# A change to a kernel

A Trainium2 kernel in raw Bass. Each change is traced through the code before it is run; then its result is given, and at the end why.

## The inputs

From the reference program:

~~~python
kernel_name = 'mk_xattn_seq_d1_seqx_r4_1eb0af'
~~~

The reference program's inputs, by name, type and shape:

~~~text
x: float32 [16, 128, 320]
ctx_768: float32 [16, 128, 192]
L0_xattn_Wq: float32 [320, 320]
L0_xattn_Wk: float32 [192, 320]
L0_xattn_Wv: float32 [192, 320]
L0_xattn_Wq_ca: float32 [4, 320]
L0_xattn_Wk_ca: float32 [192, 320]
L0_xattn_Wv_ca: float32 [192, 320]
L0_xattn_Wout: float32 [320, 320]
L0_xattn_b_out: float32 [320]
~~~

## The kernel

This version passes the check below. Parts that the changes do not touch are left out, as marked.

~~~python
from contextlib import ExitStack
import concourse.bass as bass
from concourse import mybir
F32 = mybir.dt.float32
F32R = mybir.dt.float32r
BF16 = mybir.dt.bfloat16
U32 = mybir.dt.uint32
ACT = mybir.ActivationFunctionType
ALU = mybir.AluOpType
AX = mybir.AxisListType
B, S, HID = 16, 128, 320
CAD, T = 192, 4
HEADS = 8
D = HID // HEADS
SCALE = float(D) ** -0.5
KEYS = S - T
PAIRS = B // 2
KC = 3 * D
NC = 3
PAD = KC * NC
HT = HEADS * T
XP = 128
XC = 3
CP = 2
QC = 2 * KC
KL = HID - QC
M_ROW = 96
QW = QC + M_ROW + HT
Q_CHUNKS = [slice(0, KC), slice(KC, QC), slice(QC, QW)]
# ... lines 30 to 35 stand in the diff
X_PASSES = [(0, 0, 0), (3, 0, 0), (0, 1, 0), (1, 0, 1), (4, 0, 1), (1, 1, 1), (2, 0, 2), (2, 1, 2)]
C_PASSES = [(0, 0, 0), (2, 0, 0), (0, 1, 0), (1, 0, 1), (1, 1, 1)]
BIAS_ROW = 96
X_SPLIT = 1 + XC
CTX_SPLIT = 1 + CP
P3_PART = [0, 0, 1, 1]
VW_PART = [0, 1, 0, 1]
class At:
    def __init__(self, j, a, b, kind):
        self.j, self.a, self.b, self.kind = j, a, b, kind
        self.par = b % 2
    def lin(self, per, off=0):
        if self.a == 0:
            return per * self.b + off
        return self.j * (per * self.a) + (per * self.b + off)
    def half(self, per, off=0):
        if self.a == 0:
            return per * (self.b // 2) + off
        return self.j * per + (per * (self.b // 2) + off)
    def next(self):
        return At(self.j, self.a, self.b + 1, "next")
class Ring:
    def __init__(self, prologue, first, mid, last, epilogue):
        self.lists = dict(prologue=prologue, first=first, mid=mid, last=last, epilogue=epilogue)
    def no(self, at, name):
        n = {k: len(v) for k, v in self.lists.items()}
        if at == "prologue":
            k = self.lists["prologue"].index(name)
            return k, k % 2
        if at == "epilogue":
            k = n["prologue"] + n["first"] + (PAIRS - 2) * n["mid"] + n["last"]
            k += self.lists["epilogue"].index(name)
            return k, k % 2
        k = self.lists[at.kind].index(name)
        if at.kind == "first":
            k += n["prologue"]
            return k, k % 2
        k += n["prologue"] + n["first"] - n["mid"]
        return at.lin(n["mid"], k), (n["mid"] * at.b + k) % 2
    def ago(self, at, name):
        if at.kind == "first":
            return self.no("prologue", name)
        mid, back = self.lists["mid"], len(self.lists["mid"]) - self.lists["mid"].index(name)
        assert mid[-back:] == self.lists["first"][-back:]
        start = len(self.lists["prologue"]) + len(self.lists["first"]) - len(mid)
        return at.lin(len(mid), start - back), (len(mid) * at.b + start - back) % 2
LATE_D = [["v2T"], ["VW0", "VW1"], ["VW2", "VW3"], ["CA1"]]
def of_a(end, front):
    return end * ["P3T"] + front * ["QM", "QT01", "MT", "XG", "V0", "V1"]
def of_d(late, end, front):
    return (end * ["hsT0"] + ["PV0"] + late * LATE_D[0] + end * ["out0"]
# ... lines 87 to 95 stand in the diff
    with ExitStack() as stack:
        def sb(name, shape, dt=F32):
            return stack.enter_context(nc.sbuf_tensor(name, shape, dt))
        def ps(name, dt=F32):
            return stack.enter_context(nc.psum_tensor(name, [128, 512], dt))
        def sem(name):
            return stack.enter_context(nc.semaphore(name))
        wq = sb("wq", [XP, XC, QW])
# ... lines 104 to 107 left out
        wk = raw_kv[:, 0:CP * HID].rearrange("p (c n) -> p c n", c=CP)
# ... lines 109 to 112 left out
        wout = sb("wout", [XP, XC, HID])
        out_sb = wout[:].rearrange("p c n -> p (c n)")[:, 0:2 * HID].rearrange("p (b n) -> p b n", b=2)
        started = sb("started", [XP, 2])
        wk_ca = sb("wk_ca", [CAD // 2, 2, PAD])
        wv_ca = sb("wv_ca", [CAD // 2, 2, PAD])
        wout_heads = sb("wout_heads", [KC, NC, HID])
        wq_r = sb("wq_r", [XP, 2 * XC - 1, QW], F32R)
        wk_r = sb("wk_r", [XP, 2 * CP - 1, HID], F32R)
        wv_r = sb("wv_r", [XP, 2 * CP - 1, HID], F32R)
        wout_r = sb("wout_r", [XP, 2 * XC - 1, HID], F32R)
# ... lines 123 to 125 left out
        hmask = sb("hmask", [KC, NC, HEADS, T])
# ... lines 127 to 132 left out
        ca_now = sb("ca_now", [128, 2, 4, S], BF16)
        ca_less = sb("ca_less", [128, 4, S], BF16)
        k2_blocks = sb("k2_blocks", [KC, NC, B, 3 * T])
        v2_blocks = sb("v2_blocks", [KC, NC, B, HT])
        g_blocks = sb("g_blocks", [KC, NC, B, 3, HT])
        vw_parts = [sb(f"vw_part{i}", [128, B // 4, HID], F32R) for i in range(2)]
        vw_stack = sb("vw_stack", [128, B, HID], F32R)
# ... lines 140 to 148 left out
        q_stack = [sb(f"q_stack{i}", [KC, HEADS, 2 * S], F32R) for i in range(2)]
        k_stack = [sb(f"k_stack{i}", [KC, HEADS, 2 * KEYS], F32R) for i in range(2)]
# ... lines 151 to 167 left out
        probs3 = sb("probs3", [S, 2, 4, HT], F32R)
        probs3T = sb("probs3T", [128, 2, S], F32R)
        scores = [ps("scores0"), ps("scores1")]
        turned = [ps("turned0"), ps("turned1")]
        bank_a = [ps("bank_a0"), ps("bank_a1")]
        bank_d = [ps("bank_d0"), ps("bank_d1")]
        loaded_own = sem("loaded_own")
        loaded_wq = sem("loaded_wq")
# ... lines 176 to 182 stand in the diff
        loaded_wv = sem("loaded_wv")
        loaded_x = [sem("loaded_x0"), sem("loaded_x1")]
        loaded_xT = sem("loaded_xT")
# ... lines 186 to 196 left out
        q_low = sem("q_low")
# ... lines 198 to 202 left out
        hidden_turned = sem("hidden_turned")
        hidden_low = sem("hidden_low")
        last_turned = sem("last_turned")
# ... lines 206 to 212 stand in the diff
        d_drained = sem("d_drained")
        scored = sem("scored")
        maxed = sem("maxed")
# ... lines 216 to 230 left out
        vw_stacked = [sem("vw_stacked0"), sem("vw_stacked1")]
        def g_out(masked, src, r):
            for c in range(NC):
                heads = 3 if c < 2 else 2
                for j in range(3 if r < 2 else 2):
                    last = masked(g_blocks[:, r, :, j, 3 * T * c:3 * T * c + heads * T],
                                  src[0:KC, c * B * 3 * T:c * B * 3 * T + B * heads * T]
                                      .rearrange("p (b n) -> p b n", b=B), hmask[:, 0, j, 0:1])
            return last
# ... lines 240 to 249 left out
        def _(sp):
            def load_x(row, par):
                sp.dma_start(x_sb[:, par], x[bass.ds(row, 2)].rearrange("b s h -> s b h")) \
                    .then_inc(loaded_x[par], 16)
# ... lines 254 to 261 left out
            def load_xh(pair):
                sp.dma_start(x_h[:].rearrange("p c n -> p (c n)"),
                             x_heads[bass.ds(pair, 1)].rearrange("o p n -> (o p) n")) \
                    .then_inc(loaded_xh, 16)
            def store(b, row):
                sp.dma_start(out[bass.ds(row, 1)].rearrange("b s h -> (b s) h"), out_sb[:, b, :]) \
                    .then_inc(out_free[b], 16)
            def stack_heads(parts, slots, stack_sb, done):
                for slot, part in enumerate(slots):
# ... lines 271 to 287 stand in the diff
            load_x(2, 1)
            sp.wait_ge(x_split, X_SPLIT)
            load_xT(1)
            sp.wait_ge(ctx_split, CTX_SPLIT)
            load_ctx(1)
            sp.wait_ge(q_low, 2)
            stack_heads(q_parts, Q_SLOTS, q_stack[0], q_stacked)
            sp.wait_ge(d_drained, RING_D.no("prologue", "KT01")[0] + 1)
            stack_heads(k_parts, K_SLOTS, k_stack[0], k_stacked)
            sp.wait_ge(a_filled, RING_A.no("prologue", "XG")[0] + 1)
# ... lines 298 to 300 left out
            def body(at):
# ... lines 302 to 316 left out
                if not first:
                    for b in range(2):
                        sp.wait_ge(d_drained, out_made[b])
                        store(b, before[b])
                    if more:
                        load_x(row, 1 - at.par)
                if more and ahead:
                    sp.wait_ge(x_split, x_done)
                    load_xT(pair)
                    sp.wait_ge(ctx_split, ctx_done)
                    load_ctx(pair)
                if more:
                    sp.wait_ge(d_drained, k_made)
# ... lines 330 to 346 stand in the diff
            body(At(0, 0, PAIRS - 3, "mid"))
            body(At(0, 0, PAIRS - 2, "mid"))
            body(At(0, 0, PAIRS - 1, "last"))
            for b in range(2):
                sp.wait_ge(d_drained, RING_D.no("epilogue", f"out{b}")[0] + 1)
                store(b, B - 2 + b)
            for b in range(2):
                sp.wait_ge(out_free[b], 16 * (PAIRS + 1))
        @block.gpsimd
        def _(pool):
# ... lines 357 to 368 left out
            gp.memset(xg[:, :, :, HT:HT + 1], 1.0).then_inc(made, 1)
            gp.memset(v_sb[:, :, :, :, D:D + 1], 1.0).then_inc(made, 1)
            for b in range(2):
                gp.memset(started[:, b:b + 1], 0.0).then_inc(out_free[b], 16)
            def split(src, rest, parts, base, done):
                gp.tensor_tensor(parts[:, 0, :], src, zeros[:, 0:2 * HT], ALU.add).then_inc(done, 1)
                pool.wait_ge(done, base + 1)
                gp.tensor_tensor(rest[:, :], src, parts[:, 0, :], ALU.subtract).then_inc(done, 1)
                pool.wait_ge(done, base + 2)
                gp.tensor_tensor(parts[:, 1, :], rest[:, :], zeros[:, 0:2 * HT], ALU.add) \
                    .then_inc(done, 1)
                pool.wait_ge(done, base + 3)
            def low_half(src, parts, chunks, done):
                for c in range(chunks):
                    gp.tensor_tensor(parts[1][:, c, :], src[:, c, :], parts[0][:, c, :],
                                     ALU.subtract).then_inc(done, 1)
# ... lines 385 to 392 left out
            def stack_m(at):
                base = at.lin(9, 9)
                pool.wait_ge(a_drained, RING_A.no(at, "MT")[0] + 1)
# ... lines 396 to 405 left out
            def low_weight(w, parts, full, n):
                pool.wait_ge(w_high, n)
                gp.tensor_tensor(parts[:, full + 1:], w[:, 0:full], parts[:, 0:full], ALU.subtract) \
                    .then_inc(w_parts, 1)
                pool.wait_ge(w_parts, 2 * n - 1)
                gp.tensor_tensor(parts[64:XP, full], w[64:XP, full], parts[64:XP, full],
                                 ALU.subtract).then_inc(w_parts, 1)
# ... lines 413 to 426 stand in the diff
                    low_x(at)
                    stack_m(at)
                pool.wait_ge(d_drained, RING_D.no(at, "PV2")[0] + 1)
                twice(0)
                if at.kind == "last":
                    pool.wait_ge(d_drained, RING_D.no(at, "PV3")[0] + 1)
# ... lines 433 to 435 left out
        def _(act):
            def copy(dst, src, scale=1.0):
                return nc.scalar.activation(dst, src, ACT.Copy, scale=scale)
            def piece(at, name):
                n, bank = RING_A.no(at, name)
                act.wait_ge(a_filled, n + 1)
                return bank_a[bank]
            act.dma_start(wq[:], Wq).then_inc(loaded_wq, 16)
            act.dma_start(hmask[:].rearrange("p c h t -> p (c h t)"), masks_in) \
                .then_inc(loaded_own, 16)
            act.dma_start(wqT[0:KC], WqT).then_inc(loaded_wqT, 16)
            act.wait_ge(loaded_xT, 16)
            copy(xT_r[0][:], xT[:]).then_inc(x_split, 1)
            act.wait_ge(loaded_wq, 16)
            copy(wq_r[:, 0:XC], wq[:]).then_inc(wq_split, 1)
            act.wait_ge(loaded_ctx, 16)
# ... lines 452 to 471 stand in the diff
                if name == "MT":
                    ins = copy(m[:, :].rearrange("k (b n) -> k b n", b=2),
                               src[:, 0:2 * XP].rearrange("k (b n) -> k b n", b=2)[:, :, M_ROW:])
                elif name == "XG":
                    ins = copy(xg[:, :, :, 0:HT],
                               src.rearrange("k (b h n) -> k b h n", b=2, h=HEADS))
                else:
                    if at != "prologue":
                        act.wait_ge(q_stacked, at.lin(STACK, STACK))
                    if name == "QT01":
                        ins = copy(q_parts[0][:, 0:2, :],
                                   src[0:KC, :].rearrange("p (c n) -> p c n", c=2), SCALE)
                    else:
                        copy(qm_last[:, :], src[:, 0:2 * S], SCALE)
                        ins = copy(q_parts[0][0:KL, 2, :], src[0:KL, 0:2 * S], SCALE)
                ins.then_inc(a_drained, 1)
            def high_keys(at, name):
                n, bank = RING_D.no(at, name)
                act.wait_ge(d_filled, n + 1)
                if at != "prologue":
                    act.wait_ge(k_stacked, at.lin(STACK, STACK))
                if name == "KT2":
                    ins = copy(k_parts[0][0:KL, 2, :], bank_d[bank][0:KL, 0:2 * KEYS])
                else:
                    ins = copy(k_parts[0][:, 0:2, :], bank_d[bank][0:KC, 0:4 * KEYS]
                               .rearrange("p (c n) -> p c n", c=2))
                ins.then_inc(k_high, 1)
            def values(src, par, b):
                copy(v_sb[0:KEYS, par, b, :, 0:D],
                     src[0:KEYS, 0:HID].rearrange("k (h d) -> k h d", h=HEADS)).then_inc(a_drained, 1)
            def values_before(at, b):
                n, bank = RING_A.ago(at, f"V{b}")
                act.wait_ge(a_filled, n + 1)
                values(bank_a[bank], at.par, b)
            def high_x(at):
                act.wait_ge(a_filled, RING_A.ago(at, "QT01")[0] + 1)
                act.wait_ge(loaded_xT, at.lin(16, 32))
                copy(xT_r[0][:], xT[:]).then_inc(x_split, 1)
            def high_ctx(at):
                act.wait_ge(a_filled, RING_A.ago(at, "V1")[0] + 1)
                act.wait_ge(loaded_ctx, at.lin(16, 32))
                copy(ctxT_r[0][:], ctxT[:]).then_inc(ctx_split, 1)
            def high_hidden(at, b):
                if b == 0:
                    n, bank = RING_D.no(at, "hsT0")
                    act.wait_ge(d_filled, n + 1)
# ... lines 518 to 529 left out
            def exps(n, keys):
                for half in range(2):
                    act.wait_ge(maxed, n * 2 + (half + 1))
                    for h in range(4 * half, 4 * half + 4):
                        k = h % 4
                        last = nc.scalar.activation(
                            probs[:, h, 0:keys], scores[half][:, k * keys:(k + 1) * keys], ACT.Exp,
                            bias=neg_max[:, h:h + 1])
                    last.then_inc(exped, 1)
            def turned_copy(n, keys):
                for half in range(2):
                    act.wait_ge(turned_full, n * 2 + (half + 1))
# ... lines 542 to 561 stand in the diff
                nc.scalar.activation(exp3[:], less3[:], ACT.Exp, scale=SCALE).then_inc(exp3_made, 1)
            def copy_probs3(at):
                src = piece(at, "P3T")
                copy(probs3T[:, :, :], src[:, 0:2 * S].rearrange("p (b n) -> p b n", b=2)) \
                    .then_inc(a_drained, 1)
            def body(at):
                more, first = at.kind != "last", at.kind == "first"
                if first:
                    exps_turned(unit(at, 0))
                if more:
                    high_x(at)
                if not first:
                    values_before(at, 0)
# ... lines 575 to 583 stand in the diff
                if more:
                    high_keys(at, "KT2")
                exps_turned(unit(at, 1))
                exps(unit(at, 2), KEYS)
                if more:
                    high_keys(at, "KT01")
                    front(at, "QM")
                    front(at, "QT01")
# ... lines 592 to 609 left out
        def _(dve):
            v = nc.vector
            def copy(dst, src):
                return v.tensor_copy(dst, src)
            def piece(at, name):
                n, bank = RING_D.no(at, name)
                dve.wait_ge(d_filled, n + 1)
                return bank_d[bank]
# ... lines 618 to 629 left out
            def low_x():
                dve.wait_ge(x_split, 1)
                v.tensor_tensor(xT_r[1][:], xT[:], xT_r[0][:], ALU.subtract).then_inc(x_split, XC)
            def stack_ca():
# ... lines 634 to 642 left out
                for slot, part in enumerate(CA_PART):
                    dst = ca_stack[:, :, :, T * slot:T * slot + T]
                    wide = [t.rearrange("q (b t) -> q b t", t=T).unsqueeze(2)
                            .broadcast_to([S, B, 4, T])
                            for t in (ca_parts[:, 0, :], ca_parts[:, 1, :], ca_rest[:, :])]
                    if part == 2:
                        v.tensor_tensor(dst, wide[2], wide[1], ALU.subtract).then_inc(ca_split, 1)
                    else:
                        v.tensor_copy(dst, wide[part]).then_inc(ca_split, 1)
# ... lines 652 to 657 stand in the diff
                    copy(ca_now[rows, :, j, :], ca_rows[rows, bass.ds(row, 2), :])
            def late(at, step):
                for name in LATE_D[step]:
                    src = piece(at, name)
                    if name == "v2T":
                        for c in range(NC):
                            rows = KC if c < NC - 1 else BIAS_ROW
                            ins = v.tensor_tensor(
# ... lines 666 to 671 left out
                    elif name == "CA1":
                        ins = ca_rows_out(src, 1)
                    else:
                        n = int(name[2])
                        copy(vw_parts[0][:, n, :], src[:, 0:HID]).then_inc(vw_high, 1)
                        dve.wait_ge(vw_high, n + 1)
                        ins = v.tensor_tensor(vw_parts[1][:, n, :], src[:, 0:HID],
                                              vw_parts[0][:, n, :], ALU.subtract)
                    ins.then_inc(d_drained, 1)
            def low_q(at, name):
                n, bank = RING_A.no(at, name)
                dve.wait_ge(a_drained, n + 1)
                c = slice(0, 2) if name == "QT01" else slice(2, 3)
                rows = KC if name == "QT01" else KL
                v.scalar_tensor_tensor(q_parts[1][0:rows, c, :],
                                       bank_a[bank][0:rows, 0:(c.stop - c.start) * 2 * S]
                                       .rearrange("p (c n) -> p c n", n=2 * S), SCALE,
                                       q_parts[0][0:rows, c, :], ALU.mult, ALU.subtract) \
                    .then_inc(q_low, 1)
            def front(at, name):
                src = piece(at, name)
                if name in ("KT01", "KT2"):
                    dve.wait_ge(k_high, (1 if name == "KT2" else 2) if at == "prologue"
                                else at.lin(2, 3 if name == "KT2" else 4))
                    if name == "KT01":
                        ins = v.tensor_tensor(k_parts[1][:, 0:2, :], src[0:KC, 0:4 * KEYS]
                                              .rearrange("p (c n) -> p c n", c=2),
                                              k_parts[0][:, 0:2, :], ALU.subtract)
                    else:
                        ins = v.tensor_tensor(k_parts[1][0:KL, 2, :], src[0:KL, 0:2 * KEYS],
                                              k_parts[0][0:KL, 2, :], ALU.subtract)
                else:
                    ins = copy(m_rows[:, :, :, :],
                               src[:, 0:2 * S].bitcast(BF16)
                                   .rearrange("p (b g n) -> p b g n", b=2, g=2))
                ins.then_inc(d_drained, 1)
# ... lines 708 to 713 left out
            def split_max(at, b):
                done, base = at.lin(8, 4 * b), at.lin(2, b)
                part = ca_stack[:, bass.ds(base, 1), :, MAX_COL:MAX_COL + 6] \
# ... lines 717 to 720 left out
                copy(part[:, :, :, :, 0], whole).then_inc(max_split, 1)
                dve.wait_ge(max_split, done + 1)
                v.tensor_tensor(rest, whole, part[:, :, :, :, 0], ALU.subtract) \
                    .then_inc(max_split, 1)
                dve.wait_ge(max_split, done + 2)
                copy(part[:, :, :, :, 1], rest).then_inc(max_split, 1)
                dve.wait_ge(max_split, done + 3)
                v.tensor_tensor(part[:, :, :, :, 2], rest, part[:, :, :, :, 1], ALU.subtract) \
                    .then_inc(max_split, 1)
            def place(at, b):
                dve.wait_ge(stack_turned, at.lin(2, b + 1))
                src = scores[0].bitcast(BF16)
                for j in range(4):
                    rows = slice(32 * j, 32 * j + 32)
                    last = copy(ca_less[rows, j, :], src[rows, 0:S])
                last.then_inc(placed, 1)
            def norm(at, k):
                n = unit(at, k)
                if k < 2:
                    src = piece(at, f"PV{k}")[:, 0:HEADS * (HT + 1)] \
                        .rearrange("q (h n) -> q h n", h=HEADS)
                    v.reciprocal(recip[:, k, :], src[:, :, HT]).then_inc(inverted, 1)
                    dve.wait_ge(inverted, n + 1)
                    v.tensor_tensor(by_head[:, k], src[:, :, 0:HT],
                                    recip[:, k, :].unsqueeze(2).broadcast_to([S, HEADS, HT]),
                                    ALU.mult).then_inc(d_drained, 1)
                    return
                src = piece(at, f"PV{k}")[:, 0:HEADS * (D + 1)].rearrange("q (h n) -> q h n", h=HEADS)
                v.reciprocal(recip[:, k % 2, :], src[:, :, D]).then_inc(inverted, 1)
                dve.wait_ge(inverted, n + 1)
                v.tensor_tensor(hs[:, k - 2, 0:HID].rearrange("q (h d) -> q h d", h=HEADS),
                                src[:, :, 0:D],
                                recip[:, k % 2, :].unsqueeze(2).broadcast_to([S, HEADS, D]),
                                ALU.mult).then_inc(d_drained, 1)
            def over_heads(at, k):
                dve.wait_ge(d_drained, RING_D.no(at, f"PV{k}")[0] + 1)
# ... lines 757 to 766 left out
            def softmax3_end(at):
# ... lines 768 to 772 left out
                v.tensor_tensor(p3[:].rearrange("q b (h t) -> q (b h) t", t=T), exp3[:],
                                sum3[:, 1, :].unsqueeze(2).broadcast_to([S, 2 * HEADS, T]),
                                ALU.mult).then_inc(probs3_made, 1)
                dve.wait_ge(probs3_made, at.lin(3, 1))
                wide = p3[:].unsqueeze(2).broadcast_to([S, 2, 2, HT])
                copy(probs3[:, :, 0:2, :], wide).then_inc(probs3_made, 1)
# ... lines 779 to 781 left out
            def low_hidden(at, b):
                src = piece(at, "hsT0") if b == 0 else scores[1]
                dve.wait_ge(hs_high, at.lin(2, b - 1))
                v.tensor_tensor(hsT_r[1][:, b], src[:, 0:XC * S].rearrange("p (c n) -> p c n", c=XC),
                                hsT_r[0][:, b], ALU.subtract) \
                    .then_inc(d_drained if b == 0 else hidden_low, 1)
# ... lines 788 to 792 left out
            def finish(at, b, par):
                src = piece(at, f"out{b}")
                if at == "epilogue":
                    dve.wait_ge(loaded_x[par], 16 * (PAIRS // 2))
                    dve.wait_ge(out_free[b], 16 * PAIRS)
                else:
                    dve.wait_ge(loaded_x[par], at.half(16, 16 * (at.b % 2)))
                    dve.wait_ge(out_free[b], at.lin(16))
                v.tensor_tensor(out_sb[:, b, :], src[:, 0:HID], x_sb[:, par, b, :], ALU.add) \
                    .then_inc(d_drained, 1)
            def low_ctx():
                dve.wait_ge(ctx_split, 1)
                v.tensor_tensor(ctxT_r[1][:], ctxT[:], ctxT_r[0][:], ALU.subtract) \
                    .then_inc(ctx_split, CP)
            def stack_m():
                dve.wait_ge(a_drained, RING_A.no("prologue", "MT")[0] + 1)
                copy(m_parts[:, 0, :], m[:, :]).then_inc(m_step, 1)
# ... lines 810 to 813 left out
                copy(m_parts[:, 1, :], m_rest[:, :]).then_inc(m_step, 1)
# ... lines 815 to 817 left out
                for slot, part in enumerate(M_PART):
                    dst = m_stack[:, :, :, T * slot:T * slot + T].rearrange("k b h t -> k (b h) t")
                    if part == 2:
                        v.tensor_tensor(dst, wide[2], wide[1], ALU.subtract).then_inc(m_step, 1)
                    else:
                        copy(dst, wide[part]).then_inc(m_step, 1)
            dve.wait_ge(loaded_ca, 16)
            stack_ca()
# ... lines 826 to 846 stand in the diff
                if not first:
                    low_hidden(at, 0)
                split_max(at, 1)
                if more:
                    norm(at, 0)
                place(at, 1)
# ... lines 853 to 907 left out
        def _(pe):
            mm = nc.tensor.matmul
            def fill_a(at, name):
                n, bank = RING_A.no(at, name)
                if not (isinstance(n, int) and n < 2):
                    pe.wait_ge(a_drained, n - 1)
                return bank_a[bank]
            def fill_d(at, name):
                n, bank = RING_D.no(at, name)
                if not (isinstance(n, int) and n < 2):
                    pe.wait_ge(d_drained, n - 1)
                return bank_d[bank]
            def got_a(at, name):
                pe.wait_ge(a_drained, RING_A.no(at, name)[0] + 1)
            def got_d(at, name):
                pe.wait_ge(d_drained, RING_D.no(at, name)[0] + 1)
            def turn(dst, src, rows, eye=None):
                return nc.tensor.transpose(dst, src, (ident if eye is None else eye)[0:rows, 0:rows])
            def passes(dst, steps, stationary, moving, first=True, last=True):
                for i, (w, half, c) in enumerate(steps):
                    ins = mm(dst, stationary(w, half, c), moving(w, half, c),
# ... lines 929 to 938 stand in the diff
                    r = int(name[1])
                    for c in range(NC):
                        rows, heads = (KC, 3) if c < 2 else (HID - 2 * KC, 2)
                        width = B * heads * T
# ... lines 943 to 951 stand in the diff
                        last = mm(dst[0:KC, c * B * T:(c + 1) * B * T],
                                  w[:, r, c * KC:(c + 1) * KC], caT[:, r, :],
                                  start=r == 0, stop=r == 1)
                return last
            def late(at, step):
# ... lines 957 to 963 stand in the diff
                        got_d(at, "v2T")
                        n = int(name[2])
                        for c in range(NC):
                            rows = KC if c < NC - 1 else BIAS_ROW + 1
                            last = mm(dst[:, 0:HID],
                                      v2_blocks[0:rows, c, 4 * n:4 * n + 4, :]
                                          .rearrange("p b n -> p (b n)"),
                                      wout_heads[0:rows, c, :], start=c == 0, stop=c == NC - 1)
                    else:
                        last = turn_ca(dst, 1)
                    last.then_inc(d_filled, 1)
# ... lines 975 to 979 left out
            def front(at, name):
                par = 0 if at == "prologue" else 1 - at.par
# ... lines 982 to 984 left out
                if name in ("QM", "QT01"):
                    if name == "QM":
                        pe.wait_ge(x_split, split(X_SPLIT))
                    for i, q in enumerate((2,) if name == "QM" else (0, 1)):
                        rows = XP if q == 2 else KC
# ... lines 990 to 992 left out
                elif name == "XG":
                    pe.wait_ge(q_low, split(2))
                    row = 0 if at == "prologue" else at.lin(2, 2)
                    pe.wait_ge(loaded_xh, split(16))
                    for b in range(2):
                        for r in range(NC):
                            heads = 3 if r < 2 else 2
                            last = mm(dst[:, (HEADS * b + 3 * r) * HT:(HEADS * b + 3 * r + heads) * HT],
                                      x_h[:, r, b * S:(b + 1) * S],
                                      g_blocks[:, r, bass.ds(row + b, 1), 0:heads, :]
                                          .rearrange("p b j n -> p (b j n)"),
# ... lines 1004 to 1011 stand in the diff
                    if name == "KT2":
                        pe.wait_ge(ctx_split, split(CTX_SPLIT))
                    for i, k in enumerate((0, 1) if name == "KT01" else (2,)):
                        rows = KL if k == 2 else KC
                        last = passes(dst[0:rows, i * 2 * KEYS:(i + 1) * 2 * KEYS], C_PASSES,
                                      lambda w, half, c: wk_r[:, w, K_CHUNKS[k]],
# ... lines 1018 to 1032 left out
                last.then_inc(a_filled if a else d_filled, 1)
# ... lines 1034 to 1045 left out
            def scores_turned(at, b):
                pe.wait_ge(placed, at.lin(2, b + 1))
                for half in range(2):
                    mm(turned[half][:, :], m_rows[:, b, half, :],
                       ca_less[:, :, :].rearrange("p j q -> p (j q)"), start=True, stop=True) \
                        .then_inc(turned_full, 1)
            def token_scores(at, b):
                tok, keys = slice(b * S, (b + 1) * S), slice(b * KEYS, (b + 1) * KEYS)
                if b == 0:
                    pe.wait_ge(q_stacked, at.lin(STACK, STACK))
                    pe.wait_ge(k_stacked, at.lin(STACK, STACK))
# ... lines 1057 to 1064 stand in the diff
                for half in range(2):
                    pe.wait_ge(exped, n * 2 + (half + 1))
                    for k in range(4):
                        last = turn(turned[half][0:keys, k * S:(k + 1) * S],
                                    probs[:, 4 * half + k, 0:keys], S)
                    last.then_inc(turned_full, 1)
            def weigh(at, k):
                n, b, keys = unit(at, k), k % 2, S if k < 2 else KEYS
# ... lines 1073 to 1086 left out
                last.then_inc(d_filled, 1)
# ... lines 1088 to 1091 left out
            def turn_hidden(at, b):
                if b == 0:
                    dst, done = fill_d(at, "hsT0"), d_filled
                else:
                    pe.wait_ge(maxed, at.lin(8, 4))
                    dst, done = scores[1], hidden_turned
                pe.wait_ge(hs_twice, at.lin(2, b - 1))
                turn_chunks(dst, b).then_inc(done, 1)
# ... lines 1100 to 1102 left out
            def turn_probs3(at):
                dst = fill_a(at, "P3T")
                pe.wait_ge(probs3_made, 3 * PAIRS if at == "epilogue" else at.lin(3))
# ... lines 1106 to 1108 left out
                last.then_inc(a_filled, 1)
            def add_probs3(at, b, dst, **group):
                got_a(at, "P3T")
# ... lines 1112 to 1118 stand in the diff
                if at == "epilogue":
                    pe.wait_ge(last_low, b + 1)
                elif b == 0:
                    got_d(at, "hsT0")
# ... lines 1123 to 1125 left out
                for i, (w, half, c) in enumerate(X_PASSES):
                    ins = mm(dst[:, 0:HID], hsT_r[half][:, b, c, :], wout_r[:, w, :],
                             start=first and i == 0, stop=last and i == len(X_PASSES) - 1)
                    if b == 0 and i == 2 and at != "epilogue":
                        turn_stack(at, 1)
                return ins
            def project(at, b):
# ... lines 1133 to 1146 stand in the diff
            got_d("prologue", "MsT")
            channel_scores(0, At(0, 0, 0, "first"), 0)
# ... lines 1149 to 1164 stand in the diff
                scores_turned(at, 0)
                channel_scores(unit(at, 1), at, 1)
                if not first:
# ... lines 1168 to 1221 left out
            add_probs3("epilogue", 0, dst, start=False, stop=True).then_inc(d_filled, 1)
            dst = fill_d("epilogue", "out1")
            add_probs3("epilogue", 1, dst, start=True, stop=False)
            add_hidden("epilogue", 1, dst, False, True).then_inc(d_filled, 1)
def kernel(**inputs):
# ... lines 1227 to 1251 left out
    for h in range(HEADS):
        rows = slice(h * D, (h + 1) * D)
# ... lines 1254 to 1282 left out
~~~

## The check

Each version is built for the chip and then run in the instruction-level simulator with its race detector on. The run must end, and the outputs must be finite and agree with the reference within bounds. A version can fail by a data race, a semaphore race, a deadlock, NaN or inf, wrong values, a read of memory that it has not written, or a refusal by the build. The simulator fills memory that was never written with NaN and refuses most reads of bytes that still belong to an earlier tile. The race detector takes semaphore waits and drains, with what follows from them, as order. Queue order serves between TensorE's matmuls and transposes, except in the row-tile case below; on another engine it does not order a compute instruction's write after an earlier compute instruction's read, whatever the distance. It also counts as data races, when nothing orders them, two engines on one PSUM bank and 32-partition quadrant, reads included; two matmuls from different row tiles of one tiling mode into one bank and quadrant; and two Pool instructions in which different Q7 cores both read or both write the same 16 partitions, the cores being counted from each operand's start partition. A wait on an engine's compute instruction covers its earlier compute instructions. Most reads of SBUF or PSUM bytes last written under another tensor's name are refused, padding included.

## Change 1, to the kernel above

~~~diff
--- before.py
+++ after.py
@@ -30,6 +30,7 @@
 K_CHUNKS = [slice(0, KC), slice(KC, QC), slice(QC, HID)]
 Q_SLOTS, K_SLOTS = (0, 0, 1), (0, 1, 0)
 STACK = 16 * 9
+PLACE = [3 * (h % 3) + h // 3 for h in range(HEADS)]
 M_PART = [0, 0, 0, 1, 1, 2]
 CA_PART = [0, 1, 2, 0, 1, 0]
 MAX_COL = T * len(M_PART)
@@ -87,9 +88,9 @@
             + front * ["KT2"] + late * LATE_D[1] + end * ["out1"] + ["PV1"]
             + front * ["KT01"] + late * LATE_D[2] + front * ["MsT"] + ["PV2"]
             + late * LATE_D[3] + ["PV3"])
-RING_A = Ring(["QM", "MT", "k2T", "QT01", "G0", "V0", "G2", "V1", "XG"],
+RING_A = Ring(["k2T", "QM", "G0", "MT", "QT01", "V0", "V1", "XG"],
               of_a(0, 1), of_a(1, 1), of_a(1, 0), ["P3T"])
-RING_D = Ring(["CA0", "MsT", "KT2", "KT01", "G1"],
+RING_D = Ring(["CA0", "MsT", "KT2", "KT01"],
               of_d(1, 0, 1), of_d(0, 1, 1), of_d(0, 1, 0), ["out0", "out1"])
 def attention(nc, x, x_cols, x_heads, ctx_cols, ca_cols, ca_picked, Wq, WqT, Wk, Wv, Wk_ca,
               Wv_ca, Wout, Wout_heads, masks_in, out):
@@ -176,7 +177,8 @@
         loaded_wqT = sem("loaded_wqT")
         loaded_ca = sem("loaded_ca")
         loaded_caT = sem("loaded_caT")
-        loaded_wca = sem("loaded_wca")
+        loaded_wk_ca = sem("loaded_wk_ca")
+        loaded_wv_ca = sem("loaded_wv_ca")
         loaded_wout = sem("loaded_wout")
         loaded_wh = sem("loaded_wh")
         loaded_wk = sem("loaded_wk")
@@ -206,7 +208,9 @@
         last_low = sem("last_low")
         bias_made = sem("bias_made")
         m_step = sem("m_step")
-        wca_step = sem("wca_step")
+        g_filled = sem("g_filled")
+        g1_made = sem("g1_made")
+        g2_made = sem("g2_made")
         a_filled = sem("a_filled")
         a_drained = sem("a_drained")
         d_filled = sem("d_filled")
@@ -271,17 +275,19 @@
                     for j in range(3):
                         chunks = NC if j < HEADS - 6 else NC - 1
                         sp.dma_start(
-                            stack_sb[D * slot:D * slot + D].bitcast(F32)[:, j:3 * chunks - 2 + j:3, :],
-                            parts[part][D * j:D * j + D].bitcast(F32)[:, 0:chunks, :]).then_inc(done, 16)
+                            stack_sb[D * slot:D * slot + D].bitcast(F32)[:, 3 * j:3 * j + chunks, :]
+                                .rearrange("p h n -> p (h n)"),
+                            parts[part][D * j:D * j + D].bitcast(F32)[:, 0:chunks, :]
+                                .rearrange("p c n -> p (c n)")).then_inc(done, 16)
             load_xT(0)
             sp.dma_start(caQ[:, :], ca_picked).then_inc(loaded_ca, 16)
             load_ctx(0)
             sp.dma_start(caT[:], ca_cols).then_inc(loaded_caT, 16)
+            sp.dma_start(wk_ca[:], Wk_ca).then_inc(loaded_wk_ca, 16)
             sp.dma_start(wk[:], Wk).then_inc(loaded_wk, 16)
             sp.dma_start(wv[:], Wv).then_inc(loaded_wv, 16)
             load_xh(0)
-            for w2, w2_sb in ((Wk_ca, wk_ca), (Wv_ca, wv_ca)):
-                sp.dma_start(w2_sb[:], w2).then_inc(loaded_wca, 16)
+            sp.dma_start(wv_ca[:], Wv_ca).then_inc(loaded_wv_ca, 16)
             sp.dma_start(wout[:], Wout).then_inc(loaded_wout, 16)
             sp.dma_start(wout_heads[:], Wout_heads).then_inc(loaded_wh, 16)
             load_x(0, 0)
@@ -330,17 +336,23 @@
                     stack_heads(k_parts, K_SLOTS, k_stack[1 - at.par], k_stacked)
                     sp.wait_ge(q_low, q_made)
                     stack_heads(q_parts, Q_SLOTS, q_stack[1 - at.par], q_stacked)
+                if first:
+                    sp.wait_ge(d_drained, RING_D.no(at, "VW3")[0] + 1)
+                    stack_values(0)
                 if more and ahead:
                     sp.wait_ge(a_filled, xg_made)
                     load_xh(pair)
+                if first:
+                    stack_values(1)
+            def stack_values(two):
+                for r in range(2 * two, 2 * two + 2):
+                    for slot, part in enumerate(VW_PART):
+                        sp.dma_start(
+                            vw_stack[HT * slot:HT * slot + HT].bitcast(F32)[:, 4 * r:4 * r + 4, :]
+                                .rearrange("p n h -> p (n h)"),
+                            vw_parts[part][HT * r:HT * r + HT].bitcast(F32)
+                                .rearrange("p n h -> p (n h)")).then_inc(vw_stacked[r // 2], 16)
             body(At(0, 0, 0, "first"))
-            sp.wait_ge(d_drained, RING_D.no(At(0, 0, 0, "first"), "VW3")[0] + 1)
-            for r in range(4):
-                for slot, part in enumerate(VW_PART):
-                    sp.dma_start(
-                        vw_stack[HT * slot:HT * slot + HT].bitcast(F32)
-                            .rearrange("p (n s) h -> p n s h", s=4)[:, :, r, :],
-                        vw_parts[part][HT * r:HT * r + HT].bitcast(F32)).then_inc(vw_stacked[r // 2], 16)
             with sp.Fori(0, (PAIRS - 2) // 2 - 1) as j:
                 body(At(j, 2, 1, "mid"))
                 body(At(j, 2, 2, "mid"))
@@ -413,14 +425,15 @@
                 pool.wait_ge(w_parts, 2 * n)
             low_weight(wk, wk_r, CP - 1, 1)
             low_weight(wv, wv_r, CP - 1, 2)
-            low_weight(wout, wout_r, XC - 1, 3)
             def twice(b):
                 gp.tensor_tensor(hs[:, b, HID:], hs[:, b, HID - 64:HID], zeros[:, 0:64], ALU.add) \
                     .then_inc(hs_twice, 1)
             def body(at):
                 if at.kind != "last":
                     low_ctx(at)
-                if at.kind != "first":
+                if at.kind == "first":
+                    low_weight(wout, wout_r, XC - 1, 3)
+                else:
                     pool.wait_ge(d_drained, RING_D.ago(at, "PV3")[0] + 1)
                     twice(1)
                 if at.kind != "last":
@@ -452,20 +465,13 @@
             copy(ctxT_r[0][:], ctxT[:]).then_inc(ctx_split, 1)
             def high_weight(w, parts, full):
                 copy(parts[:, 0:full + 1], w[:]).then_inc(w_high, 1)
-            act.wait_ge(loaded_wk, 16)
-            high_weight(wk, wk_r, CP - 1)
             def setup(name):
-                src = piece("prologue", name)
-                if name == "k2T":
-                    act.wait_ge(loaded_own, 16)
-                    for j in range(3):
-                        ins = nc.scalar.activation(
-                            k2_blocks[:, :, :, T * j:T * j + T],
-                            src[0:KC, 0:NC * B * T].rearrange("p (c b t) -> p c b t", c=NC, b=B),
-                            ACT.Copy, scale=hmask[:, 0, j, 0:1])
-                else:
-                    ins = g_out(copy, src, int(name[1]))
-                ins.then_inc(a_drained, 1)
+                act.wait_ge(loaded_own, 16)
+                if name == "G2":
+                    act.wait_ge(g_filled, 2)
+                    g_out(copy, turned[1], 2).then_inc(g2_made, 1)
+                else:
+                    g_out(copy, piece("prologue", name), 0).then_inc(a_drained, 1)
             def front(at, name):
                 par = 0 if at == "prologue" else 1 - at.par
                 src = piece(at, name)
@@ -542,20 +548,20 @@
                     copy(probsT[0:keys, 4 * half:4 * half + 4, :],
                          turned[half][0:keys, :].rearrange("k (h q) -> k h q", h=4)) \
                         .then_inc(turned_out, 1)
+            act.wait_ge(a_drained, RING_A.no("prologue", "k2T")[0] + 1)
             front("prologue", "QM")
+            setup("G0")
+            front("prologue", "MT")
+            act.wait_ge(loaded_wk, 16)
+            high_weight(wk, wk_r, CP - 1)
             act.wait_ge(loaded_wv, 16)
             high_weight(wv, wv_r, CP - 1)
-            front("prologue", "MT")
-            setup("k2T")
             front("prologue", "QT01")
+            setup("G2")
             high_keys("prologue", "KT2")
             high_keys("prologue", "KT01")
-            setup("G0")
             values(piece("prologue", "V0"), 0, 0)
-            setup("G2")
             values(piece("prologue", "V1"), 0, 1)
-            act.wait_ge(loaded_wout, 16)
-            high_weight(wout, wout_r, XC - 1)
             front("prologue", "XG")
             def exps3(at):
                 act.wait_ge(less3_made, at.lin(1, 1))
@@ -575,9 +581,11 @@
                     values_before(at, 1)
                 if more:
                     high_ctx(at)
+                if first:
+                    act.wait_ge(loaded_wout, 16)
+                    high_weight(wout, wout_r, XC - 1)
                 if not first:
                     exps_turned(unit(at, 0))
-                if not first:
                     high_hidden(at, 0)
                     copy_probs3(at)
                     high_hidden(at, 1)
@@ -652,6 +660,31 @@
             def ca_rows_out(src, n):
                 return copy(ca_rows[:, 8 * n:8 * n + 8, :],
                             src.bitcast(BF16).rearrange("p (b q) -> p b q", b=8))
+            def keys_ca():
+                n, bank = RING_A.no("prologue", "k2T")
+                dve.wait_ge(a_filled, n + 1)
+                for j in range(3):
+                    last = v.tensor_scalar(
+                        k2_blocks[:, :, :, T * j:T * j + T],
+                        bank_a[bank][0:KC, 0:NC * B * T].rearrange("p (c b t) -> p c b t", c=NC, b=B),
+                        hmask[:, 0, j, 0:1], None, ALU.mult)
+                last.then_inc(a_drained, 1)
+            def g_heads(src, r):
+                heads_in = 3 if r < 2 else 2
+                for c in range(NC):
+                    width = T * (3 if c < 2 else 2)
+                    rows, shape = src[0:KC], [KC, B, heads_in, width]
+                    last = v.tensor_tensor(
+                        g_blocks[:, r, :, 0:heads_in, 3 * T * c:3 * T * c + width],
+                        rows[:, c * B * 3 * T:c * B * 3 * T + B * width]
+                            .rearrange("p (b n) -> p b n", b=B).unsqueeze(2).broadcast_to(shape),
+                        hmask[:, 0, 0:heads_in, 0:1].unsqueeze(1).broadcast_to(shape), ALU.mult)
+                return last
+            def pick_first(src):
+                for j in range(4):
+                    rows = slice(32 * j, 32 * j + 32)
+                    copy(ca_now[rows, :, j, :], src[rows].bitcast(BF16)[:, 0:2 * S]
+                         .rearrange("p (b q) -> p b q", b=2))
             def pick_ca(row):
                 for j in range(4):
                     rows = slice(32 * j, 32 * j + 32)
@@ -826,21 +859,21 @@
             low_wq()
             low_x()
             dve.wait_ge(loaded_own, 16)
+            keys_ca()
+            low_q("prologue", "QM")
+            pick_first(piece("prologue", "CA0"))
             ca_rows_out(piece("prologue", "CA0"), 0).then_inc(d_drained, 1)
-            dve.wait_ge(d_drained, RING_D.no("prologue", "CA0")[0] + 1)
-            pick_ca(0)
             stack_m()
-            low_q("prologue", "QM")
             front("prologue", "MsT")
+            dve.wait_ge(g_filled, 1)
+            g_heads(turned[0], 1).then_inc(g1_made, 1)
             low_ctx()
             low_q("prologue", "QT01")
             maxima(0, S)
             split_max(At(0, 0, 0, "first"), 0)
             front("prologue", "KT2")
+            place(At(0, 0, 0, "first"), 0)
             front("prologue", "KT01")
-            place(At(0, 0, 0, "first"), 0)
-            g_out(lambda o, i, mask: v.tensor_scalar(o, i, mask, None, ALU.mult),
-                  piece("prologue", "G1"), 1).then_inc(d_drained, 1)
             def body(at):
                 more, first = at.kind != "last", at.kind == "first"
                 maxima(unit(at, 1), S)
@@ -929,10 +962,9 @@
                              start=first and i == 0, stop=last and i == len(steps) - 1)
                 return ins
             def setup(name):
-                dst = (fill_d if name == "G1" else fill_a)("prologue", name)
+                dst = turned[int(name[1]) - 1] if name in ("G1", "G2") else fill_a("prologue", name)
                 if name == "k2T":
-                    pe.wait_ge(q_low, 1)
-                    last = project_ca(dst, wk_ca)
+                    last = project_ca(dst, wk_ca, loaded_wk_ca)
                 else:
                     got_a("prologue", "k2T")
                     pe.wait_ge(loaded_wqT, 16)
@@ -943,9 +975,9 @@
                         last = mm(dst[0:KC, c * B * 3 * T:c * B * 3 * T + width],
                                   wqT[0:rows, c, r * KC:(r + 1) * KC],
                                   k2_blocks[0:rows, c, :, 0:heads * T], start=True, stop=True)
-                last.then_inc(d_filled if name == "G1" else a_filled, 1)
-            def project_ca(dst, w):
-                pe.wait_ge(loaded_wca, 32)
+                last.then_inc(a_filled if name in ("k2T", "G0") else g_filled, 1)
+            def project_ca(dst, w, loaded):
+                pe.wait_ge(loaded, 16)
                 pe.wait_ge(loaded_caT, 16)
                 for c in range(NC):
                     for r in range(2):
@@ -957,7 +989,7 @@
                 for name in LATE_D[step]:
                     dst = fill_d(at, name)
                     if name == "v2T":
-                        last = project_ca(dst, wv_ca)
+                        last = project_ca(dst, wv_ca, loaded_wv_ca)
                     elif name[:2] == "VW":
                         pe.wait_ge(loaded_wh, 16)
                         pe.wait_ge(bias_made, 2)
@@ -1004,8 +1036,7 @@
                                       start=True, stop=True)
                 elif name == "MT":
                     got_a(at, "QM")
-                    if at != "prologue":
-                        pe.wait_ge(q_low, at.lin(2, 3))
+                    pe.wait_ge(q_low, 1 if at == "prologue" else at.lin(2, 3))
                     for b in range(2):
                         last = turn(dst[:, b * XP:(b + 1) * XP], qm_last[:, b * S:(b + 1) * S], XP)
                 elif name in ("KT01", "KT2"):
@@ -1057,8 +1088,8 @@
                 for half in range(2):
                     for k in range(4):
                         last = mm(scores[half][:, k * KEYS:(k + 1) * KEYS],
-                                  q_stack[at.par][:, 4 * half + k, tok],
-                                  k_stack[at.par][:, 4 * half + k, keys],
+                                  q_stack[at.par][:, PLACE[4 * half + k], tok],
+                                  k_stack[at.par][:, PLACE[4 * half + k], keys],
                                   start=True, stop=True)
                     last.then_inc(scored, 1)
             def turn_probs(n, keys):
@@ -1112,7 +1143,12 @@
                 pe.wait_ge(vw_stacked[0], 16 * 8)
                 if at == "epilogue" or at.b > 1:
                     pe.wait_ge(vw_stacked[1], 16 * 8)
-                seq = B - 2 + b if at == "epilogue" else at.lin(2, b - 2)
+                if at == "epilogue":
+                    seq = 4 * (2 + b) + B // 4 - 1
+                elif at.a == 0:
+                    seq = 4 * b + B // 4 - 1
+                else:
+                    seq = at.j + 4 * (2 * at.b + b - 2)
                 return mm(dst[:, 0:HID], probs3T[:, b, :],
                           vw_stack[:, bass.ds(seq, 1), :].rearrange("p g n -> p (g n)"), **group)
             def add_hidden(at, b, dst, first, last):
@@ -1133,14 +1169,17 @@
                 dst = fill_d(at, f"out{b}")
                 add_probs3(at, b, dst, start=True, stop=False)
                 add_hidden(at, b, dst, False, True).then_inc(d_filled, 1)
+            setup("k2T")
             pe.wait_ge(made, 3)
             pe.wait_ge(wq_split, 3)
             front("prologue", "QM")
             pe.wait_ge(ca_split, 4 + len(CA_PART))
             dst = fill_d("prologue", "CA0")
             turn_ca(dst, 0).then_inc(d_filled, 1)
+            setup("G0")
             front("prologue", "MT")
-            setup("k2T")
+            setup("G1")
+            setup("G2")
             pe.wait_ge(made, 6)
             front("prologue", "MsT")
             front("prologue", "QT01")
@@ -1149,16 +1188,14 @@
             pe.wait_ge(w_parts, 2)
             front("prologue", "KT2")
             front("prologue", "KT01")
-            setup("G0")
-            setup("G1")
             turn_stack(At(0, 0, 0, "first"), 0)
             pe.wait_ge(q_low, 2)
             pe.wait_ge(w_parts, 4)
             front("prologue", "V0")
-            setup("G2")
             front("prologue", "V1")
-            got_a("prologue", "G2")
-            got_d("prologue", "G1")
+            got_a("prologue", "G0")
+            pe.wait_ge(g1_made, 1)
+            pe.wait_ge(g2_made, 1)
             front("prologue", "XG")
             def body(at):
                 more, first = at.kind != "last", at.kind == "first"
~~~

### Trace

1. Hunks in order.
 - `PLACE` table for `q_stack`/`k_stack` head positions.
 - Ring A prologue goes from 9 to 8 pieces (G2 leaves, order changes). Ring D prologue goes from 5 to 4 (G1 leaves).
 - `loaded_wca` splits into `loaded_wk_ca` and `loaded_wv_ca`.
 - `wca_step` goes; `g_filled`, `g1_made`, `g2_made` arrive.
 - SP: `stack_heads` writes consecutive heads, loads are reordered, `stack_values` runs inside the first body with a new `vw_stack` order.
 - Pool: `low_weight(wout...)` moves into the first body.
 - ACT: `setup` loses k2T, G2 reads `turned[1]`, the prologue is reordered, wout moves into the first body.
 - DVE: `keys_ca`, `g_heads`, `pick_first`; the prologue is reordered.
 - PE: G1/G2 go into `turned`, MT waits `q_low`, `PLACE` in `token_scores`, `seq` in `add_probs3`, the prologue is reordered.

2. Head placement. Part row block j, chunk c is head h = 3c+j. The DMA puts it at `3 * j + c`. `PLACE[h]` = 3(h%3)+h//3 gives 0,3,6,1,4,7,2,5, which is the same map. For j=2, `chunks` is 2, filling 6 and 7, so nothing overruns 8. The count is 3 slots × 3 j × 16 = 144 = `STACK`. Closed.

3. Ring A banks: k2T 0/bank 0, QM 1/1, G0 2/0, MT 3/1, QT01 4/0, V0 5/1, V1 6/0, XG 7/1.
 - G0 needs a_drained ≥ 1, which is k2T.
 - MT reuses QM's bank, which DVE `low_q` also reads; `pe.wait_ge(q_low, 1 if at == "prologue" ...)` covers that read.
 - QT01 waits a_drained ≥ 3 (G0).
 - V1 reuses QT01's bank after `pe.wait_ge(q_low, 2)`.
 - The first body starts at QM 8/0, QT01 9/1, MT 10/0, XG 11/1. MT waits q_low for QM, and XG waits `q_low` for QT01.
 - Other indices come through `Ring.no` and `Ring.ago`, which use list lengths.

4. Is `a_drained` now raced, with DVE adding k2T's count and ACT the rest? ACT runs `act.wait_ge(a_drained, ... "k2T" ... + 1)` before its first increment, in `front("prologue", "QM")`. Value 1 can only be k2T's. Closed.

5. Ring D: CA0 0/0, MsT 1/1, KT2 2/0, KT01 3/1, then PV0 4/0. KT2 waits d_drained ≥ 1, and both `pick_first` and `ca_rows_out` read CA0 before that increment on DVE. PV0 waits d_drained ≥ 3, which is KT2. ACT's read of KT2 precedes DVE's through `k_high`. Closed.

6. Deadlock walk of the prologue.
 - PE k2T needs only DMAs. DVE does stack_ca, low_wq, low_x, then keys_ca on a_filled 1: a_drained 1.
 - PE QM needs x_split 4 (ACT 1 + DVE 3), already posted. ACT drains QM: 2. DVE `low_q`: q_low 1.
 - PE CA0 needs ca_split, from stack_ca. G0 follows; ACT drains it: 3. MT: 4. DVE `stack_m` waits for 4, and no ACT step before MT needs stack_m.
 - PE G1 and G2 give g_filled 1, 2. MsT needs stack_m; QT01 needs 3; ACT drains QT01: 5.
 - KT2 needs w_parts 2. ACT wrote wk before QT01 and Pool follows. ctx_split 3 needs DVE `low_ctx`, after g_heads, whose g_filled is already up.
 - DVE `place` now sits before KT01. It needs `turn_stack`, which follows PE's KT01 fill; that fill needs only d_drained ≥ 2. No cycle.
 - XG needs a_drained ≥ 6, reached at V0. Closed.

7. `turned` reuse. G1 and G2 are the first writers there in the printed prologue, each 3·192 minus 64 = 512 columns, one bank. Could body `scores_turned` overwrite a bank still being read? `pe.wait_ge(g1_made, 1)` and `pe.wait_ge(g2_made, 1)` stand before XG, ahead of the body. They also cover g_blocks r=1 and r=2; `got_a("prologue", "G0")` covers r=0.

8. New operands.
 - `keys_ca`: PSUM fp32 in, `[120,3,16,4]`, scalar `[120,1]`; hmask is waited through `loaded_own`.
 - `g_heads`: three free dims `[16,3,12]` (width 8 for c=2), one input in PSUM and one in SBUF. The Trainium skill forbids two PSUM tensor inputs to VectorE; only one is used. hmask `[120,3,1]` unsqueezes to `[120,1,3,1]` and broadcasts. Values equal `g_out`'s.
 - `pick_first`: bf16 reads of PSUM at quadrant starts, 256 elements as 2×128, equal to `ca_rows` rows 0 and 1. The Trainium skill allows any dtype for a PSUM read.

9. Removed block: the DVE wait on CA0's `d_drained` before `pick_ca(0)`. `pick_first` reads PSUM, so it does not need `ca_rows`. Does a later `pick_ca` read `ca_rows` unordered? A same-engine VectorE read after write needs a semaphore by the Trainium skill. `split_max` in the prologue runs `dve.wait_ge(max_split, done + 1)`, on a later DVE instruction, which covers `ca_rows_out`. `ca_now` reaches PE through `got_d("prologue", "MsT")`. Closed.

10. wout moved. `out_sb` overlays `wout`; could DVE `finish` overwrite bytes ACT or Pool still reads, or PE read wout_r early? PE's own wait for w_parts 6 is in no printed line. Yet Pool runs `low_weight(wout...)` before `low_x(at)` in the first body. PE's QM there waits the full `x_split`, including Pool's part, so it covers Pool's earlier instructions and, via `w_high`, ACT's. The first `finish` and first use of wout_r are in a later body. ACT's wout step waits only for its DMA, after `high_ctx`, and Pool's `low_ctx` needs `high_ctx`, not the wout step, so a cycle is unlikely.

11. `vw_stack`. VWn row block r is batch 4n+r; the new position is 4r+n. So batch s sits at 4(s%4)+s//4. Per semaphore: 2 r × 4 slots × 16 = 128 = 16·8.
 - Loop, at.b=1: s=4j+b, position j+4b; formula j+4(2+b−2), equal.
 - Loop, at.b=2: s=4j+2+b, position j+4(2+b), equal.
 - Epilogue: s=14+b, position 4(2+b)+3, equal.
 - `at.a == 0`: 4b+3 is s=12+b, right for pair 7 only.

12. Do other a==0 bodies reach `add_probs3`? SP peels pairs 5, 6 and 7 with a=0. If PE peeled alike, pair 5 would need 4b+2 and fail. PE's loop lines are left out. SP's peel fits its `ahead` loads, which PE has no counterpart for; a PE loop j=0..2 over pairs 1 to 6 leaves only "last" with a=0. The formula for a==0 names the last batch group, which fits that. This stays an open risk.

13. SP timing. The VW3 wait now precedes `load_xh(pair)` for pair 2. VW3 follows VW2 and KT01 in ring D and needs no XG beyond pair 1, whose x_h load was issued in the SP prologue. `stack_values` is defined before `body` is called. No cycle.

14. Weighing: no printed line yields a race, hang or wrong value. The riskiest new access is the `vw_stack` index; it closes by the arithmetic of step 11, subject to the unseen PE loop. A leftover use of `wca_step` in an unprinted line is a smaller risk. The forecast is a pass.

Verdict before the run: it passes the check (chance of passing: 82 in 100).

### Result

The version passed the check. It also gave the right result on a Trainium2 chip.

## Why change 1 passed

A near version failed with a data race:

~~~text
PsumBankConflict: PSUM bank conflict (core 0): PE WRITE(bank_d1) and the earlier DVE READ(bank_d1) both use PSUM bank 7, partitions 0-31, and nothing orders them: the earlier instruction is DVE instruction #36 and engine PE is only synchronized with DVE instructions through #35.
Prior Instruction I-1048 : DVE TensorCopy wait:S[d_filled]>=2 out=[dt.bfloat16@m_rows_set:[[512, 128], [1, 512]]] in=[dt.bfloat16@bank_d1_set:[[1024, 128], [1, 512]]]  update:S[d_drained]++1
[cut]
~~~

From that version to this one (the hunks that bear on the fault; 3 others are left out):

~~~diff
--- before.py
+++ after.py
@@ -89,7 +89,7 @@
             + front * ["KT01"] + late * LATE_D[2] + front * ["MsT"] + ["PV2"]
             + late * LATE_D[3] + ["PV3"])
-RING_A = Ring(["k2T", "QM", "G0", "MT", "QT01", "G2", "V0", "V1", "XG"],
+RING_A = Ring(["k2T", "QM", "G0", "MT", "QT01", "V0", "V1", "XG"],
               of_a(0, 1), of_a(1, 1), of_a(1, 0), ["P3T"])
-RING_D = Ring(["CA0", "MsT", "G1", "KT2", "KT01"],
+RING_D = Ring(["CA0", "MsT", "KT2", "KT01"],
               of_d(1, 0, 1), of_d(0, 1, 1), of_d(0, 1, 0), ["out0", "out1"])
 def attention(nc, x, x_cols, x_heads, ctx_cols, ca_cols, ca_picked, Wq, WqT, Wk, Wv, Wk_ca,
@@ -860,5 +866,6 @@
             stack_m()
             front("prologue", "MsT")
-            g_heads(piece("prologue", "G1"), 1).then_inc(d_drained, 1)
+            dve.wait_ge(g_filled, 1)
+            g_heads(turned[0], 1).then_inc(g1_made, 1)
             low_ctx()
             low_q("prologue", "QT01")
@@ -956,5 +963,5 @@
                 return ins
             def setup(name):
-                dst = (fill_d if name == "G1" else fill_a)("prologue", name)
+                dst = turned[int(name[1]) - 1] if name in ("G1", "G2") else fill_a("prologue", name)
                 if name == "k2T":
                     last = project_ca(dst, wk_ca, loaded_wk_ca)
@@ -969,5 +976,5 @@
                                   wqT[0:rows, c, r * KC:(r + 1) * KC],
                                   k2_blocks[0:rows, c, :, 0:heads * T], start=True, stop=True)
-                last.then_inc(d_filled if name == "G1" else a_filled, 1)
+                last.then_inc(a_filled if name in ("k2T", "G0") else g_filled, 1)
             def project_ca(dst, w, loaded):
                 pe.wait_ge(loaded, 16)
@@ -1173,8 +1180,8 @@
             front("prologue", "MT")
             setup("G1")
+            setup("G2")
             pe.wait_ge(made, 6)
             front("prologue", "MsT")
             front("prologue", "QT01")
-            setup("G2")
             got_d("prologue", "MsT")
             channel_scores(0, At(0, 0, 0, "first"), 0)
~~~

`Ring.no` numbers a piece by its place in the list. Drainers wait for that number plus one, while PE raises `d_filled` in issue order. This code therefore needs the list order and PE's fill order to agree.

Here PE fills CA0, MsT, KT2, KT01, exactly `RING_D = Ring(["CA0", "MsT", "KT2", "KT01"],`. G1, issued between CA0 and MsT, goes to `turned[0]` and counts on `g_filled`, so `d_filled` ≥ 2 means MsT.

The near version listed "CA0", "MsT", "G1", but PE called `setup("G1")` before `front("prologue", "MsT")`, with G1 raising `d_filled`. CA0 made 1 and G1 made 2. DVE's MsT copy waits `S[d_filled]>=2` and reads bank_d1, MsT's bank, so G1's increment could release it before MsT was filled. The message names that DVE read and a PE write of bank_d1. The write is likely MsT's own fill: MsT has number 1, so `fill_d` gives it no wait. KT2, the next piece in that bank, would wait for `d_drained` ≥ 2, which is MsT's drain.

The list rule comes from the code, the bank conflict from the message; the PSUM page gives the same bank-and-quadrant hazard for the chip.

The trace in hindsight. Steps 5 and 6 decide it: 5 gives the ring D numbers, 6 walks PE's order with G1 and G2 on `g_filled`. Neither compares list order with fill order as a rule, the very place where the near version broke. Recounted: XG is number 7 and waits for 6, reached at V0; `vw_stack` positions j+4b, j+4(2+b), 4b+3 and 4(2+b)+3 all match. Step 12 guessed the left-out PE loop; right values support that guess. Step 10 rests on left-out first uses of wout_r, step 14 on unseen lines for `wca_step`; the pass settles both for the check, and the chip run gave right results.

To carry over. When pieces of a shared bank ring are reissued or moved, compare the name list with the filling engine's issue order, since here each drainer waits for a count that an out-of-order fill can meet.
